# A change to a kernel

A Trainium2 kernel in Tile. Each change is traced through the code before it is run; then its result is given, and at the end why.

## The inputs

From the reference program:

~~~python
kernel_name = 'mk_decoder_postln_d1_seqx_r2_0d2d95'
~~~

The reference program's inputs, by name, type and shape:

~~~text
x: float32 [8, 512, 512]
ctx_1024: float32 [8, 512, 512]
mask_BxS2_bf1: bool [8, 512]
L0_attn_ln_w: float32 [512]
L0_attn_ln_b: float32 [512]
L0_attn_in_proj_w: float32 [512, 2048]
L0_attn_conv_w: float32 [1024, 4]
L0_attn_conv_b: float32 [1024]
L0_attn_x_proj_w: float32 [1024, 64]
L0_attn_dt_proj_w: float32 [32, 1024]
L0_attn_dt_proj_b: float32 [1024]
L0_attn_A_log: float32 [1024, 16]
L0_attn_D_param: float32 [1024]
L0_attn_out_proj_w: float32 [1024, 512]
L0_attn_res_scale: float32 [1]
L0_xattn_Wq: float32 [512, 512]
L0_xattn_bq: float32 [512]
L0_xattn_Wk: float32 [512, 512]
L0_xattn_bk: float32 [512]
L0_xattn_Wv: float32 [512, 512]
L0_xattn_bv: float32 [512]
L0_xattn_Wo: float32 [512, 512]
L0_xattn_bo: float32 [512]
L0_ffn_wg: float32 [32, 512]
L0_ffn_w1: float32 [32, 512, 512]
L0_ffn_w2: float32 [32, 512, 512]
L0_ffn_w3: float32 [32, 512, 512]
L0_ffn_sw1: float32 [512, 512]
L0_ffn_sw2: float32 [512, 512]
L0_ffn_sw3: float32 [512, 512]
~~~

## The kernel

This version passes the check below. Parts that the changes do not touch are left out, as marked.

~~~python
from contextlib import ExitStack
import concourse.bass as bass
import concourse.tile as tile
from concourse import mybir
from concourse.masks import make_identity
F32 = mybir.dt.float32
I32 = mybir.dt.int32
U8 = mybir.dt.uint8
AF = mybir.ActivationFunctionType
ALU = mybir.AluOpType
AX = mybir.AxisListType
PSUM = bass.MemoryType.PSUM
DRAM = bass.MemoryType.DRAM
P = 128
B, S, D = 8, 512, 512
DC = D // P
EPS = 1e-5
LN_EXP = "natural_log_exp_and_others"
DI = 1024
NST = 16
RANK = 32
CC = DI // P
T = 256
NT_ = T // P
NG = 4
HP = P // 2
NPB = 3
NH = 16
HD = 32
SC = S // P
E = 32
K = 4
G = 8
EG = E // G
LG = 4
N = B * S
CAP = int(1.25 * N * K / E)
SLOTS = E * CAP
CJ = CAP // P
HALF = CAP // 2
ROW = D + E + 1
def rsqrt(nc, pool, var, n, name):
    v = pool.tile([P, n], F32, tag=f"{name}v")
    nc.vector.tensor_scalar(v, var, EPS, None, ALU.add)
    r = pool.tile([P, n], F32, tag=f"{name}r")
    nc.scalar.activation(r, v, AF.Ln)
    nc.scalar.activation(r, r, AF.Exp, scale=-0.5)
    m = pool.tile([P, n], F32, tag=f"{name}m")
# ... lines 49 to 51 left out
    o = pool.tile([P, n], F32, tag=f"{name}o")
    nc.vector.tensor_tensor(o, r, m, ALU.mult)
    return o
def layernorm(nc, pool, tiles, outs, name):
    n = len(tiles)
    mv = pool.tile([P, n, 2], F32, tag=f"{name}mv")
    for j, t in enumerate(tiles):
        st = pool.tile([P, 6], F32, tag=f"{name}st")
        nc.vector.bn_stats(st, t)
        nc.vector.bn_aggr(mv[:, j, :], st)
    r = rsqrt(nc, pool, mv[:, :, 1], n, name)
    less = pool.tile([P, n], F32, tag=f"{name}less")
    nc.vector.scalar_tensor_tensor(less, mv[:, :, 0], -1.0, r, ALU.mult, ALU.mult)
    for j, (t, o) in enumerate(zip(tiles, outs)):
        nc.scalar.activation(o, t, AF.Identity, bias=less[:, j : j + 1], scale=r[:, j : j + 1])
def layers(ctx, tc, a, x1d, filld, based, xbuf):
    nc = tc.nc
    cp = ctx.enter_context(tc.tile_pool(name="l_const", bufs=1))
    sm = ctx.enter_context(tc.tile_pool(name="l_small", bufs=2))
    gm = ctx.enter_context(tc.tile_pool(name="l_gate", bufs=1))
    p1 = ctx.enter_context(tc.tile_pool(name="l_p1", bufs=1))
    p2 = ctx.enter_context(tc.tile_pool(name="l_p2", bufs=2))
    p3 = ctx.enter_context(tc.tile_pool(name="l_p3", bufs=2))
    bcp = ctx.enter_context(tc.tile_pool(name="l_bc", bufs=4))
    dp = ctx.enter_context(tc.tile_pool(name="l_dram", bufs=2, space=DRAM))
    psm = ctx.enter_context(tc.tile_pool(name="l_psm", bufs=2, space=PSUM))
    psy = ctx.enter_context(tc.tile_pool(name="l_psy", bufs=1, space=PSUM))
    pss = ctx.enter_context(tc.tile_pool(name="l_pss", bufs=2, space=PSUM))
    pso = ctx.enter_context(tc.tile_pool(name="l_pso", bufs=1, space=PSUM))
    ident = cp.tile([P, P], F32, name="l_ident")
    make_identity(nc, ident)
    twice = cp.tile([P, HP], F32, name="l_twice")
    nc.vector.tensor_tensor(twice, ident[:, 0:HP], ident[:, HP:P], ALU.add)
    def const(name, shape, src):
        t = cp.tile(shape, F32, name=f"l_{name}")
        nc.sync.dma_start(t, src)
        return t
    def rows(w):
        return w.rearrange("(c p) f -> p c f", p=P)
    lnw = const("lnw", [P, DC], a["ln_w"])
    lnb = const("lnb", [P, DC], a["ln_b"])
    cw = const("cw", [P, CC, 4], rows(a["conv_w"]))
# ... lines 94 to 97 left out
    dpar = const("dpar", [P, CC], a["D_param"])
    rs = const("rs", [P, 1], a["res_scale"].partition_broadcast(P))
    aneg = cp.tile([P, CC, 2, NST // NG, NG // 2], F32, name="l_aneg")
# ... lines 101 to 110 left out
    conv_tail = cp.tile([P, CC, 3], F32, name="l_conv_tail")
    state = cp.tile([P, CC, NST // NG, NG], F32, name="l_state")
    nothing = cp.tile([P, NG, 1], F32, name="l_nothing")
    nc.gpsimd.memset(nothing, 0.0)
    das = [cp.tile([P, NG, T + 1], F32, name=f"l_da{i}") for i in range(2)]
# ... lines 116 to 121 left out
    bo = const("bo", [P, D], a["bo"].partition_broadcast(P))
    wg = const("wg", [P, DC, E], rows(a["wg"]))
    ones = cp.tile([P, P], F32, name="l_ones")
    nc.gpsimd.memset(ones, 1.0)
    before = cp.tile([P, P], F32, name="l_before")
# ... lines 127 to 129 left out
    lower = cp.tile([P, G, G], F32, name="l_lower")
# ... lines 131 to 139 left out
    early = cp.tile([P, SC, E], F32, name="l_early")
# ... lines 141 to 143 left out
    first = cp.tile([P, SC, E], F32, name="l_first")
    nc.gpsimd.iota(
        first, pattern=[[0, SC], [CAP, E]], base=-SLOTS, channel_multiplier=0, allow_small_or_imprecise_dtypes=True
    )
    taken = cp.tile([P, SC + 1, E], F32, name="l_taken")
    nc.gpsimd.memset(taken, 0.0)
    qas, kas = [], []
    for i in range(NPB):
        qas.append(cp.tile([P, S], F32, name=f"l_qa{i}"))
        kas.append(cp.tile([P, S], F32, name=f"l_ka{i}"))
# ... lines 154 to 156 left out
    va = cp.tile([P, SC, NH // 2, 3 * HD], F32, name="l_va")
    nc.gpsimd.memset(va[:, :, :, HD : 2 * HD], 1.0)
    mu8 = p3.tile([P, D], F32, tag="row", name="mu8").bitcast(U8)[0:B, 0:S]
    nc.sync.dma_start(mu8, a["mask"])
    fl = p3.tile([P, D], F32, tag="row", name="fl")
    nc.vector.tensor_copy(fl[0:B, :], mu8)
    nc.vector.tensor_scalar(fl[0:B, :], fl[0:B, :], -1.0, 1e8, ALU.add, ALU.mult)
    nc.sync.dma_start(filld, fl[0:B, :])
    def big(tag, name):
        return p1.tile([P, SC * (ROW if tag == "s1" else D)], F32, tag=tag, name=name)
    def quad(tag, name):
        return big(tag, name)[:, 0 : DC * S].rearrange("p (c t) -> p c t", c=DC)
    zero = big("s3", "zero")[:, 0:ROW]
    nc.gpsimd.memset(zero, 0.0)
    nc.gpsimd.iota(zero.bitcast(I32)[:, D + E :], pattern=[[0, 1]], base=N, channel_multiplier=1)
    nc.sync.dma_start(based[N : N + P, :], zero[:, 0:D])
    def clear(e):
        nc.sync.dma_start(
            xbuf[e * CAP : (e + 1) * CAP, :].rearrange("(j p) d -> p j d", p=P),
            zero.unsqueeze(1).to_broadcast([P, CJ, ROW]),
        )
    def pieces():
        w_in, w_out = rows(a["in_proj_w"]), rows(a["out_proj_w"])
        xs = [w_in[:, :, 2 * q * P : 2 * (q + 1) * P] for q in range(CC // 2)]
        zs = [w_in[:, :, DI + 2 * q * P : DI + 2 * (q + 1) * P] for q in range(CC // 2)]
        outs = [w_out[:, 2 * q : 2 * q + 2, :] for q in range(CC // 2)]
        n = B * (S // T)
        order = list(xs)
        for i in range(n):
            order += (outs if i else []) + zs + (xs if i + 1 < n else [])
        order += outs
        got = None
        for src in order + [None]:
            nxt = None
            if src is not None:
                nxt = p2.tile([P, 4 * 2 * P], F32, tag="wm", name="wm").rearrange(
                    "p (c f) -> p c f", c=src.shape[1]
                )
                nc.sync.dma_start(nxt, src)
            if got is not None:
                yield got
            got = nxt
    piece = pieces()
    def load_x(b, t, f):
        f["xt"] = xt = p1.tile([P, NT_, D], F32, tag="xt", name="xt")
        nc.sync.dma_start(xt, a["x"][b, t * T : (t + 1) * T, :].rearrange("(j p) d -> p j d", p=P))
    def norm_x(f):
        xt = f["xt"]
        xs = [xt[:, j, :] for j in range(NT_)]
        layernorm(nc, sm, xs, xs, "ln1")
    def flip_x(q, f):
        if q == 0:
            f["xnT"], f["xs"] = p1.tile([P, DC, T], F32, tag="xnT", name="xnT"), {}
        xn, xnT = f["xt"], f["xnT"]
        ps = psm.tile([P, 2, T], F32, tag="mm", name="ps_t")
        for i in range(2):
            dc = 2 * q + i
            for j in range(NT_):
                nc.tensor.transpose(ps[:, i, j * P : (j + 1) * P], xn[:, j, dc * P : (dc + 1) * P], ident)
        def scaled():
            for i in range(2):
                dc = 2 * q + i
                nc.scalar.activation(
                    xnT[:, dc, :], ps[:, i, :], AF.Identity, bias=lnb[:, dc : dc + 1], scale=lnw[:, dc : dc + 1]
                )
        return scaled
    def project(f, name):
        w = next(piece)
        ps = psm.tile([P, 2, T], F32, tag="mm", name=name)
        for i in range(2):
            for dc in range(DC):
                nc.tensor.matmul(
                    ps[:, i, :],
                    w[:, dc, i * P : (i + 1) * P],
                    f["xnT"][:, dc, :],
                    start=(dc == 0),
                    stop=(dc == DC - 1),
                )
        return ps
    def convolve(t, q, f):
        c0 = 2 * q
        ps = project(f, "ps_x")
        def first_tap():
            xp = p1.tile([P, 2, T + 3], F32, tag="xp", name="xp")
            if t == 0:
                nc.gpsimd.memset(xp[:, :, 0:3], 0.0)
            else:
                nc.gpsimd.tensor_copy(xp[:, :, 0:3], conv_tail[:, c0 : c0 + 2, :])
            nc.scalar.copy(xp[:, :, 3:], ps)
            if t < S // T - 1:
                nc.gpsimd.tensor_copy(conv_tail[:, c0 : c0 + 2, :], xp[:, :, T : T + 3])
            f["xs"][q] = xs = p2.tile([P, 2, T], F32, tag="xs", name="xs", bufs=6)
            for i in range(2):
                c = c0 + i
                nc.scalar.activation(
                    xs[:, i, :], xp[:, i, 0:T], AF.Identity, bias=cb[:, c : c + 1], scale=cw[:, c, 0:1]
                )
            def other_taps():
                for i in range(2):
                    acc = xs[:, i, :]
                    for k in range(1, 4):
                        nc.vector.scalar_tensor_tensor(
                            acc, xp[:, i, k : k + T], cw[:, c0 + i, k : k + 1], acc, ALU.mult, ALU.add
                        )
            return other_taps
        return first_tap
    def gate_x(q, f):
        if q == 0:
            f["zs"] = p1.tile([P, CC, T], F32, tag="zs", name="zs")
        ps = project(f, "ps_z")
        return lambda: nc.scalar.copy(f["zs"][:, 2 * q : 2 * q + 2, :], ps) and None
    def silu(*tiles):
        for v in tiles:
            tc.keep_in_program_order(nc.scalar.activation(v, v, AF.Silu))
        tc.keep_in_program_order(nc.scalar.preload_act_table_set(LN_EXP))
    def x_proj(f):
        psd = psm.tile([P, 2, T], F32, tag="mm", name="ps_d")
        for c in range(CC):
            nc.tensor.matmul(
                psd[0:64, 0, :], w_x[:, c, :], f["xs"][c // 2][:, c % 2, :], start=(c == 0), stop=(c == CC - 1)
            )
        def spill():
            f["xd"] = xd = p1.tile([64, T], F32, tag="xd", name="xd")
            nc.scalar.copy(xd, psd[0:64, 0, :])
            f["scr"] = scr = dp.tile([2 * NST, T], F32, tag="scr", name="scr")
            nc.sync.dma_start(scr, xd[RANK : RANK + 2 * NST, :])
        return spill
    def bcast(f, g):
        got = []
        for r0 in (g * NG, NST + g * NG):
            t = bcp.tile([P, NG // 2, T], F32, tag="bc", name="bc")
            for r in range(2):
                n0 = r0 + r * NG // 2
                nc.sync.dma_start(
                    t[r * HP : (r + 1) * HP], f["scr"][n0 : n0 + NG // 2, :].partition_broadcast(HP)
                )
            got.append(t.unsqueeze(1).to_broadcast([P, 2, NG // 2, T]))
        return got
    def prepare(q, f):
        ps = psm.tile([P, 2, T], F32, tag="mm", name="ps_dt")
        for i in range(2):
            c = 2 * q + i
            nc.tensor.matmul(
                ps[:, i, :], w_dt[:, c * P : (c + 1) * P], f["xd"][0:RANK, :], start=True, stop=True
            )
        def exponentials():
            u = p1.tile([P, 2, T], F32, tag="u", name="u")
            dt = p1.tile([P, 2, T], F32, tag="dt", name="dt")
            for i in range(2):
                c = 2 * q + i
                nc.scalar.activation(u[:, i, :], ps[:, i, :], AF.Abs, bias=b_dt[:, c : c + 1])
                nc.scalar.activation(dt[:, i, :], ps[:, i, :], AF.Relu, bias=b_dt[:, c : c + 1])
            nc.scalar.activation(u, u, AF.Exp, scale=-1.0)
            l = p1.tile([P, 2, T], F32, tag="l", name="l")
            nc.scalar.activation(l, u, AF.Ln, bias=1.0)
            w = dtx = p1.tile([P, 2, T], F32, tag="dtx", name="dtx")
            nc.scalar.activation(w, u, AF.Identity, bias=1.0)
            def both():
                nc.vector.scalar_tensor_tensor(w, w, -1.0, u, ALU.add, ALU.subtract)
                nc.vector.tensor_tensor(l, l, w, ALU.subtract)
                nc.vector.tensor_tensor(dt, dt, l, ALU.add)
                nc.vector.tensor_tensor(dtx, dt, f["xs"][q], ALU.mult)
                for i in range(2):
                    c = 2 * q + i
                    nc.scalar.activation(
                        f["xs"][q][:, i, :], f["xs"][q][:, i, :], AF.Identity, scale=dpar[:, c : c + 1]
                    )
                f["ready", q] = []
                for src in (dt, dtx):
                    to = p2.tile([P, 2, 2, T], F32, tag=f"both{len(f['ready', q])}", name="both")
                    for r in range(2):
                        for j in range(2):
                            nc.sync.dma_start(to[r * HP : (r + 1) * HP, :, j, :], src[j * HP : (j + 1) * HP])
                    f["ready", q].append(to)
            return both
        return exponentials
    def decays(c, g, dt, da):
        for n in range(NG):
            j, m = n // 2, n % 2
            nc.scalar.activation(da[:, n, 1:], dt[:, c % 2, j, :], AF.Exp, scale=aneg[:, c, j, g, m : m + 1])
    def carry(t, c, g):
        last = state[:, c, g].unsqueeze(2)
        h = p3.tile([P, NG, T + 1], F32, tag="h", name="h", bufs=4)
        nc.scalar.copy(h[:, :, 0:1], last if t else nothing)
        return h
    def scan(t, c, g, dtx, bc, da, h):
        steps = h.rearrange("p (j m) t -> p j m t", j=2)[:, :, :, 1:]
        nc.vector.tensor_tensor(
            steps, dtx[:, c % 2].unsqueeze(2).to_broadcast([P, 2, NG // 2, T]), bc[0], ALU.mult
        )
        flat = h.rearrange("p n t -> p (n t)")
        nc.vector.tensor_tensor_scan(flat, da.rearrange("p n t -> p (n t)"), flat, 0.0, ALU.mult, ALU.add)
        if t < S // T - 1:
            nc.vector.tensor_copy(state[:, c, g].unsqueeze(2), h[:, :, T : T + 1])
    def collect(c, g, h, bc, py, f):
        if g == 0:
            for j in range(2):
                nc.tensor.matmul(
                    py[j * HP : (j + 1) * HP, c % 2, :],
                    ident[:, j * HP : (j + 1) * HP],
                    f["xs"][c // 2][:, c % 2, :],
                    start=(c % 2 == 0),
                    stop=False,
                )
        steps = h.rearrange("p (j m) t -> p j m t", j=2)[:, :, :, 1:]
        nc.vector.tensor_tensor(steps, steps, bc[1], ALU.mult)
        for m in range(NG // 2):
            for j in range(2):
                s = (g, m, c % 2)
                nc.tensor.matmul(
                    py[j * HP : (j + 1) * HP, c % 2, :],
                    twice,
                    h[:, j * 2 + m, 1:],
# ... lines 370 to 372 left out
    def gated(q, f, py):
        f["xs"].pop(q)
        pair = f["zs"][:, 2 * q : 2 * q + 2, :]
        nc.vector.tensor_tensor(pair, pair, py, ALU.mult)
    def twice_x(b, t, f):
        f["o"] = o = p1.tile([P, NT_, D], F32, tag="xt", name="o")
        nc.sync.dma_start(o, a["x"][b, t * T : (t + 1) * T, :].rearrange("(j p) d -> p j d", p=P))
        nc.scalar.mul(o, o, 2.0)
    def back(half, b, t, f):
        if half == 0:
            f["po"] = [psm.tile([P, D], F32, tag="mm", name="po") for j in range(NT_)]
        yg, o, pos = f["zs"], f["o"], f["po"]
        for q in range(half * CC // 4, (half + 1) * CC // 4):
            w = next(piece)
            for j in range(NT_):
                for i in range(2):
                    c = 2 * q + i
                    nc.tensor.matmul(
                        pos[j], yg[:, c, j * P : (j + 1) * P], w[:, i, :], start=(c == 0), stop=(c == CC - 1)
                    )
        if half == 0:
            return
        def norm():
            outs = [o[:, j, :] for j in range(NT_)]
            for j in range(NT_):
                nc.vector.scalar_tensor_tensor(outs[j], pos[j], rs, outs[j], ALU.mult, ALU.add)
            layernorm(nc, sm, outs, outs, "ln2")
            r0 = b * S + t * T
            nc.sync.dma_start(x1d[r0 : r0 + T, :].rearrange("(j p) d -> p j d", p=P), o)
        return norm
    loaded = {}
    def load(name):
        loaded[name] = w = p2.tile([P, DC, D], F32, tag="wa", name="wa")
        nc.sync.dma_start(w, rows(a[name]))
    def new(shape, name):
        return gm.tile([P, SC, *shape], F32, tag=name, name=name)
    def wide(t, shape):
        return t.to_broadcast([P, SC, *shape])
    def pick(b, x2t, x2T, st):
        pl = psm.tile([P, SC, E], F32, tag="mm", name="ps_l")
        for j in range(SC):
            for dc in range(DC):
                nc.tensor.matmul(
                    pl[:, j, :], x2T[:, dc, j * P : (j + 1) * P], wg[:, dc, :], start=(dc == 0), stop=(dc == DC - 1)
                )
        return lambda: choose(b, x2t, pl, st)
    def choose(b, x2t, pl, st):
        m1 = new([1], "g_m1")
        nc.vector.tensor_reduce(m1, pl, AX.X, ALU.max)
        sc = new([E], "g_sc")
        nc.vector.tensor_tensor(sc, pl, wide(m1, [E]), ALU.subtract)
        nc.scalar.activation(sc, sc, AF.Exp)
        nc.vector.tensor_reduce(m1, sc, AX.X, ALU.add)
        nc.vector.reciprocal(m1, m1)
        nc.vector.tensor_tensor(sc, sc, wide(m1, [E]), ALU.mult)
        gs = new([G], "g_gs")
        nc.vector.tensor_reduce(gs.unsqueeze(3), sc.rearrange("p j (g e) -> p j g e", g=G), AX.X, ALU.max)
        rank = new([G], "g_rank")
        square = [P, SC, G, G]
        other = gs.unsqueeze(2).to_broadcast(square)
        own = gs.unsqueeze(3).to_broadcast(square)
        eq = gm.tile(square, F32, tag="g_eq", name="g_eq")
        nc.vector.tensor_tensor(eq, other, own, ALU.is_equal)
        nc.vector.tensor_tensor(eq, eq, lower.unsqueeze(1).to_broadcast(square), ALU.mult)
        gt = gm.tile(square, F32, tag="g_gt", name="g_gt")
        nc.vector.tensor_tensor(gt, other, own, ALU.is_gt)
        nc.vector.tensor_tensor(gt, gt, eq, ALU.add)
        nc.vector.tensor_reduce(rank.unsqueeze(3), gt, AX.X, ALU.add)
        nc.vector.tensor_scalar(rank, rank, float(LG), None, ALU.is_lt)
        kept = rank.unsqueeze(3).to_broadcast([P, SC, G, EG])
        work = new([E], "g_work")
        w4 = work.rearrange("p j (g e) -> p j g e", g=G)
        nc.vector.tensor_tensor(w4, sc.rearrange("p j (g e) -> p j g e", g=G), kept, ALU.mult)
        nc.vector.tensor_scalar(rank, rank, -1.0, None, ALU.add)
        nc.vector.tensor_tensor(w4, w4, kept, ALU.add)
        picked = []
        w = new([K], "g_w")
        for k in range(K):
            nc.vector.tensor_reduce(w[:, :, k : k + 1], work, AX.X, ALU.max)
            oh = gm.tile([P, SC, E], F32, tag=f"g_oh{k}", name="g_oh")
            nc.vector.tensor_tensor(
                oh, work, wide(w[:, :, k : k + 1], [E]), ALU.is_equal
            )
            nc.vector.tensor_tensor(oh, oh, early, ALU.mult)
            m2 = new([1], "g_m2")
            nc.vector.tensor_reduce(m2, oh, AX.X, ALU.max)
# ... lines 459 to 476 left out
    def place(picked, any_, st):
        flat = any_.rearrange("p j e -> p (j e)")
        pbn = psm.tile([P, 2, SC * E], F32, tag="mm", name="ps_b")
        pb, pn = pbn[:, 0, :], pbn[:, 1, :]
        nc.tensor.matmul(pb, before, flat, start=True, stop=True)
        nc.tensor.matmul(pn, ones, flat, start=True, stop=True)
        return lambda: locate(picked, pb, pn, st)
    def locate(picked, pb, pn, st):
        for j in range(SC):
            nc.vector.tensor_tensor(taken[:, j + 1, :], taken[:, j, :], pn[:, j * E : (j + 1) * E], ALU.add)
        pos = new([E], "g_sc")
# ... lines 488 to 499 left out
        st["dest"] = dest = gm.tile([P, SC, K], I32, tag="g_dest", name="dest")
        nc.vector.tensor_scalar(dest, ds_, float(SLOTS), None, ALU.add)
    def send(j, st):
        for k in range(K):
            put = nc.gpsimd.indirect_dma_start(
                out=xbuf,
                out_offset=bass.IndirectOffsetOnAxis(ap=st["dest"][:, j, k : k + 1], axis=0),
                in_=st["x2t"][:, j, :],
                in_offset=None,
                bounds_check=SLOTS - 1,
                oob_is_err=False,
            )
            tc.declare_no_dep(put.ins, group="slots", reason="other slots")
            tc.add_to_no_dep_group("slots", put.ins)
    def units(b):
        st = {}
        todo = []
        def unit(weight):
            return lambda fn: todo.append((weight, fn, False))
        @unit(0)
        def _():
            load("Wv")
            st["cT"] = cT = quad("s2", "cT")
            nc.sync.dma_start(cT, rows(a["ctx"][b]))
            st["mk"] = mk = p1.tile([P, S], U8, tag="mk", name="mk")
            nc.sync.dma_start(mk, a["mask"][b : b + 1, :].to_broadcast([P, S]))
            st["x1T"] = quad("s1", "x1T")
        def fetch(j):
            st["xr", j] = xr = p2.tile([P, D], F32, tag="xr", name="xr")
            nc.sync.dma_start(xr, x1d[b * S + j * P : b * S + (j + 1) * P, :])
        def flip(j):
            xr = st.pop(("xr", j))
            if j + 1 < SC:
                fetch(j + 1)
            ps = psm.tile([P, DC, P], F32, tag="mm", name="ps_tr")
            for dc in range(DC):
                nc.tensor.transpose(ps[:, dc, :], xr[:, dc * P : (dc + 1) * P], ident)
            return lambda: nc.scalar.copy(st["x1T"][:, :, j * P : (j + 1) * P], ps) and None
        def dense(lhs, rhs):
            ps = psm.tile([P, S], F32, tag="mm", name="ps_p")
            for dc in range(DC):
                nc.tensor.matmul(ps, lhs(dc), rhs(dc), start=(dc == 0), stop=(dc == DC - 1))
            return ps
        def values(pc):
            if pc == 0:
                load("Wk")
            w, cT = loaded["Wv"], st["cT"]
            ps = dense(lambda dc: cT[:, dc, pc * P : (pc + 1) * P], lambda dc: w[:, dc, :])
            return lambda: nc.scalar.copy(
                va[:, pc].rearrange("p i (j d) -> p i j d", d=HD)[:, :, 0:3:2, :],
                ps.rearrange("p (i j d) -> p i j d", j=2, d=HD),
            ) and None
        def keys(oc):
            if oc == 0:
                load("Wq")
                st["kT"] = quad("s4", "kT")
            w, cT = loaded["Wk"], st["cT"]
            ps = dense(lambda dc: w[:, dc, oc * P : (oc + 1) * P], lambda dc: cT[:, dc, :])
            return lambda: nc.vector.scalar_tensor_tensor(
                st["kT"][:, oc, :], ps, bk[:, oc : oc + 1], st["mk"], ALU.add, ALU.mult
            ) and None
        def queries(oc):
            if oc == 0:
                load("Wo")
                st["qT"] = quad("s3", "qT")
            w, x1T = loaded["Wq"], st["x1T"]
            ps = dense(lambda dc: w[:, dc, oc * P : (oc + 1) * P], lambda dc: x1T[:, dc, :])
            return lambda: nc.scalar.activation(
                st["qT"][:, oc, :], ps, AF.Identity, bias=bq[:, oc : oc + 1], scale=HD**-0.5
            ) and None
        def spread(i):
            n = (b * NH // 2 + i) % NPB
            st[i] = qa, ka = qas[n], kas[n]
            for j in range(2):
                r0, r1 = (i % 2) * 2 * HD + j * HD, j * 2 * HD
                nc.sync.dma_start(qa[r1 : r1 + HD, :], st["qT"][r0 : r0 + HD, i // 2, :])
                nc.sync.dma_start(ka[r1 : r1 + HD, :], st["kT"][r0 : r0 + HD, i // 2, :])
                nc.sync.dma_start(ka[r1 + HD : r1 + HD + 1, :], filld[b : b + 1, :])
        def maximum(i, lt):
            qa, ka = st[i]
            if lt == 0:
                st["mx", i] = p2.tile([P, SC, 2], F32, tag="mx", name="mx")
            ps = pss.tile([P, 2, S], F32, tag="sc", name="ps_s")
            for j in range(2):
                r = slice(j * 2 * HD, j * 2 * HD + HD + 1)
                nc.tensor.matmul(ps[:, j, :], qa[r, lt * P : (lt + 1) * P], ka[r, :], start=True, stop=True)
            mx = st["mx", i]
            return lambda: nc.vector.tensor_reduce(mx[:, lt, :].unsqueeze(2), ps, AX.X, ALU.max) and None
        def negate(i):
            mx = st.pop(("mx", i))
            pm = psm.tile([P, S], F32, tag="mm", name="ps_m")
            for lt in range(SC):
                nc.tensor.transpose(pm[0:2, lt * P : (lt + 1) * P], mx[:, lt, :], ident)
            def put():
                nm = p3.tile([P, D], F32, tag="row", name="nm")
                nc.scalar.mul(nm[0:2, :], pm[0:2, :], -1.0)
                for j in range(2):
                    r0 = j * 2 * HD + HD + 1
                    nc.sync.dma_start(st[i][0][r0 : r0 + 1, :], nm[j : j + 1, :])
            return put
        def weigh(i, kc):
            qa, ka = st[i]
            ps = pss.tile([P, 2, S], F32, tag="sc", name="ps_t")
            for j in range(2):
                r = slice(j * 2 * HD, j * 2 * HD + HD + 2)
                nc.tensor.matmul(ps[:, j, :], ka[r, kc * P : (kc + 1) * P], qa[r, :], start=True, stop=True)
            def exponentials():
                st["eT", i, kc] = eT = p2.tile([P, 2, S], F32, tag="eT", name="eT")
                nc.scalar.activation(eT, ps, AF.Exp)
            return exponentials
        def gather(i, kc):
            if kc == 0:
                st["po"] = pso.tile([P, S], F32, tag="po", name="po")
# ... lines 613 to 625 left out
            def split():
                raw = p3.tile([P, D], F32, tag="row", name="raw")
                nc.scalar.copy(raw, po)
                if i % 2 == 0:
                    st["total"] = p1.tile([P, S], F32, tag="total", name="total")
                attT, total, oc = st["attT"], st["total"], i // 2
                for j in range(2):
                    r0, r1 = (0, HD) if j == 0 else (3 * HD, 2 * HD)
                    to = slice((i % 2) * 2 * HD + j * HD, (i % 2) * 2 * HD + (j + 1) * HD)
                    nc.sync.dma_start(attT[to, oc, :], raw[r0 : r0 + HD, :])
                    nc.sync.dma_start(total[to, :], raw[r1 : r1 + HD, :])
            return split
        def divide(oc):
            attT, total = st["attT"], st["total"]
            r = p3.tile([P, D], F32, tag="row", name="r")
            nc.scalar.activation(r, total, AF.Ln)
            nc.scalar.activation(r, r, AF.Exp, scale=-1.0)
            nc.vector.tensor_tensor(total, total, r, ALU.mult)
            nc.vector.scalar_tensor_tensor(total, total, -2.0, r, ALU.add, ALU.mult)
            nc.vector.scalar_tensor_tensor(
                attT[:, oc, :], attT[:, oc, :], -1.0, total, ALU.mult, ALU.mult
            )
        def output(lt):
            if lt == 0:
                st["x2t"] = big("s1", "x2t").rearrange("p (j r) -> p j r", j=SC)
                st["x2"] = [st["x2t"][:, j, 0:D] for j in range(SC)]
            xr = st.pop(("xr", lt))
            if lt + 1 < SC:
                fetch(lt + 1)
            w, attT = loaded["Wo"], st["attT"]
            pp = dense(lambda dc: attT[:, dc, lt * P : (lt + 1) * P], lambda dc: w[:, dc, :])
            def add_up():
                nc.vector.tensor_tensor(xr, pp, xr, ALU.add)
                nc.vector.tensor_tensor(st["x2"][lt], xr, bo, ALU.add)
                if lt == SC - 1:
                    layernorm(nc, sm, st["x2"], st["x2"], "ln3")
            return add_up
        def flip2(j):
            if j == 0:
                load("sw3")
                st["x2T"] = quad("s4", "x2T")
            ps = psm.tile([P, DC, P], F32, tag="mm", name="ps_tr")
            for dc in range(DC):
                nc.tensor.transpose(ps[:, dc, :], st["x2"][j][:, dc * P : (dc + 1) * P], ident)
            return lambda: nc.scalar.copy(st["x2T"][:, :, j * P : (j + 1) * P], ps) and None
        def hidden(name, ic):
            x2T = st["x2T"]
            if name == "sw1" and ic == 0:
                st["hT"] = quad("s3", "hT")
            if name == "sw3" and ic == 0:
                load("sw2")
            w, hT = loaded[name], st["hT"]
            ps = dense(lambda dc: w[:, dc, ic * P : (ic + 1) * P], lambda dc: x2T[:, dc, :])
            def use():
                if name == "sw3":
                    nc.vector.tensor_tensor(hT[:, ic, :], hT[:, ic, :], ps, ALU.mult)
                    return
                nc.scalar.copy(hT[:, ic, :], ps)
                if ic == DC - 1:
                    silu(hT)
            return use
        def shared(j):
            w, hT = loaded["sw2"], st["hT"]
            pz = dense(lambda dc: hT[:, dc, j * P : (j + 1) * P], lambda dc: w[:, dc, :])
            def out():
                z = p3.tile([P, D], F32, tag="row", name="z")
                nc.vector.tensor_tensor(z, pz, st["x2"][j], ALU.add)
                r0 = b * S + j * P
                nc.sync.dma_start(based[r0 : r0 + P, :], z)
            return out
        def add(weight, fn, *args, dry=False):
            todo.append((weight, lambda: fn(*args), dry))
        for j in range(SC):
            add(3.4, values, j)
        for j in range(DC):
            add(3.4, keys, j)
            if j == 2:
                add(0, fetch, 0)
        for j in range(SC):
            add(0.5, flip, j)
        for j in range(DC):
            add(3.4, queries, j, dry=(j == 0))
        add(0, spread, 0)
        add(0, spread, 1)
        pairs, ahead = NH // 2, SC + 2
        late = []
        def max_at(m):
            if late:
                add(0.4, negate, late.pop())
            if m < pairs * SC:
                add(0.9, maximum, m // SC, m % SC)
                if m % SC == SC - 1:
                    late.append(m // SC)
        for m in range(ahead):
            max_at(m)
        add(0, load, "sw1")
        for n in range(pairs * SC + 4):
            i, k = n // SC, n % SC
            if k == 0 and i + 2 < pairs:
                add(0, spread, i + 2)
            max_at(n + ahead)
            if i < pairs:
                add(0.9, weigh, i, k)
            if 0 < n <= pairs * SC:
                add(0.9, gather, (n - 1) // SC, (n - 1) % SC)
            if n > 3 and (n - 3) % (2 * SC) == 0:
                add(0, divide, (n - 3) // (2 * SC) - 1, dry=(n > pairs * SC))
        add(0, fetch, 0)
        for lt in range(SC):
            add(3.4, output, lt)
        for j in range(SC):
            add(0.5, flip2, j, dry=(j == 0))
        for ic in range(DC):
            add(3.4, hidden, "sw1", ic, dry=(ic == 0))
            if ic == 0:
                add(1.5, lambda: pick(b, st["x2t"], st["x2T"], st))
        for ic in range(DC):
            add(3.4, hidden, "sw3", ic)
            if ic == (2 if b == B - 1 else 3):
                add(0.5, lambda: place(*st["picked"], st))
        sends = [(0, send, j, st) for j in range(SC)]
        if b == B - 1:
            for part in sends:
                add(*part)
        for j in range(SC):
            add(3.4, shared, j, dry=(j == 0))
            if b < B - 1:
                add(*sends[j])
        return todo
    load("Wo")
    rep = p3.tile([P, D], F32, tag="row", name="rep")
    psb = psm.tile([P, D], F32, tag="mm", name="ps_bo")
    for dc in range(DC):
# ... lines 759 to 761 left out
        )
    nc.vector.tensor_tensor(bo, bo, psb, ALU.add)
    chunks = [(b, t) for b in range(B) for t in range(S // T)]
    steps = [(q, g, i) for q in range(CC // 2) for g in range(NST // NG) for i in range(2)]
    left = []
    def settle():
        got = [part() for part in left]
        left[:] = [x for x in got if x]
    def dry():
        while left:
            settle()
    def do(fn, *args, first=False):
        if first:
            dry()
        rest = fn(*args)
        settle()
        if rest:
            left.append(rest)
    def work(k):
        front = 6.9 if k in (1, 2) else 3.4 if 3 <= k < 7 or k in (12, 15, 18, 21, 24) else 1.0 if k in (11, 26) else 0.0
        return 1.2 + front
    f = {}
    load_x(0, 0, f)
    norm_x(f)
    for q in range(DC // 2):
        do(flip_x, q, f)
    for q in range(CC // 2):
        do(convolve, 0, q, f, first=(q == 0))
    dry()
    silu(*f["xs"].values())
    do(x_proj, f)
    dry()
    do(prepare, 0, f)
    dry()
    bc, n = bcast(f, 0), 0
    decays(0, 0, f["ready", 0][0], das[0])
    old, side = None, []
    for i, (b, t) in enumerate(chunks):
        nf = {}
        after = chunks[i + 1] if i + 1 < len(chunks) else None
        if t == 0 and b:
            side, spent = units(b - 1), 0.0
            own = [work(k) for k in range(len(steps))] * 2
            whole = sum(own) + sum(x[0] for x in side)
        py = None
        for k, (q, g, ci) in enumerate(steps):
            if ci == 0:
                if (q, g) != (CC // 2 - 1, NST // NG - 1):
                    bcn = bcast(f, (g + 1) % (NST // NG))
                else:
                    bcn = bcast(nf, 0) if after else None
            h = carry(t, 2 * q + ci, g)
            if k + 1 < len(steps) or after:
                nq, ng, ni = steps[(k + 1) % len(steps)]
                decays(2 * nq + ni, ng, (f if k + 1 < len(steps) else nf)["ready", nq][0], das[(n + 1) % 2])
            scan(t, 2 * q + ci, g, f["ready", q][1], bc, das[n % 2], h)
            n += 1
            if k % 8 == 0:
                if k:
                    gated(q - 1, f, py)
                elif old:
                    gated(CC // 2 - 1, old[2], old[3])
                py = psy.tile([P, 2, T], F32, tag="py", name="py")
            if k == 0 and old:
                twice_x(*old[:3])
            if k in (1, 2) and old:
                do(back, k - 1, *old[:3], first=True)
            if 3 <= k < 7:
                do(gate_x, k - 3, f, first=(k == 3))
            if k == 7:
                dry()
                silu(f["zs"])
            if k % 8 == 3:
                if q + 1 < CC // 2:
                    do(prepare, q + 1, f)
                elif after:
                    do(prepare, 0, nf)
            if after:
                if k == 5:
                    load_x(*after, nf)
                if k == 9:
                    norm_x(nf)
                if k == 11:
                    for j in range(DC // 2):
                        do(flip_x, j, nf)
                if k in (12, 15, 18, 21):
                    do(convolve, after[1], (k - 12) // 3, nf, first=(k == 12))
                if k == 23:
                    dry()
                    silu(*nf["xs"].values())
                if k == 24:
                    do(x_proj, nf)
            if side and (k >= 3 or t and k == 0):
                at = t * len(steps) + k + 1
                while side and spent + sum(own[:at]) <= whole * at / len(own):
                    w, fn, alone = side.pop(0)
                    spent += w
                    do(fn, first=alone)
            settle()
            collect(2 * q + ci, g, h, bc, py, f)
            if ci == 1:
                bc = bcn
            if i < 2 and k % 2:
                clear(i * E // 2 + k // 2)
        while t and side:
            _, fn, alone = side.pop(0)
            do(fn, first=alone)
        old = (b, t, f, py)
        f = nf
    gated(CC // 2 - 1, old[2], old[3])
    twice_x(*old[:3])
    for j in range(2):
        do(back, j, *old[:3], first=True)
    dry()
    for _, fn, alone in units(B - 1):
        do(fn, first=alone)
    dry()
def experts(ctx, tc, a, xbuf, based):
    nc = tc.nc
    cp = ctx.enter_context(tc.tile_pool(name="e_const", bufs=1))
    wp = ctx.enter_context(tc.tile_pool(name="e_w", bufs=2))
    p2 = ctx.enter_context(tc.tile_pool(name="e_p2", bufs=2))
    psh = ctx.enter_context(tc.tile_pool(name="e_psh", bufs=4, space=PSUM))
    pst = ctx.enter_context(tc.tile_pool(name="e_pst", bufs=2, space=PSUM))
    pso = ctx.enter_context(tc.tile_pool(name="e_pso", bufs=2, space=PSUM))
    ident = cp.tile([P, P], F32, name="e_ident")
    make_identity(nc, ident)
    def load(e):
        got = []
        xe = p2.tile([P, CJ, ROW], F32, tag="xe", name="xe")
        nc.sync.dma_start(xe, xbuf[e * CAP : (e + 1) * CAP, :].rearrange("(j p) d -> p j d", p=P))
        got.append(xe)
        for n in ("w1", "w3", "w2"):
            w = wp.tile([P, DC, D], F32, tag=n, name=n)
            nc.sync.dma_start(w, a[n][e].rearrange("(c p) f -> p c f", p=P))
            got.append(w)
        return got
    nxt = load(0)
    for e in range(E):
        xe, w1, w3, w2 = nxt
        nxt = load(e + 1) if e + 1 < E else None
        xT = p2.tile([P, DC, CAP], F32, tag="xT", name="xT")
        for j in range(CJ):
            ps = pst.tile([P, D], F32, tag="tr", name="ps_t")
# ... lines 906 to 908 left out
        hT = p2.tile([P, DC, CAP], F32, tag="hT", name="hT")
        for ic in range(DC):
            for hf in range(2):
                cols = slice(hf * HALF, (hf + 1) * HALF)
                p_1 = psh.tile([P, HALF], F32, tag="h", name="ps_h1")
# ... lines 914 to 917 left out
                p_3 = psh.tile([P, HALF], F32, tag="h", name="ps_h3")
# ... lines 919 to 924 left out
        for j in range(CJ):
            po = pso.tile([P, D], F32, tag="po", name="po")
# ... lines 927 to 930 left out
            y = p2.tile([P, D], F32, tag="y", name="y", bufs=2 * CJ)
# ... lines 932 to 940 left out
def finish(ctx, tc, based, out):
    nc = tc.nc
    sm = ctx.enter_context(tc.tile_pool(name="c_small", bufs=4))
    pp = ctx.enter_context(tc.tile_pool(name="c_p", bufs=4))
    tc.keep_in_program_order(nc.scalar.preload_act_table_set(LN_EXP))
    for i in range(B):
        rows = slice(i * S, (i + 1) * S)
        acc = pp.tile([P, SC, D], F32, tag="acc", name="acc")
        nc.sync.dma_start(acc, based[rows, :].rearrange("(j p) d -> p j d", p=P))
        o = pp.tile([P, SC, D], F32, tag="o", name="o")
        layernorm(nc, sm, [acc[:, j, :] for j in range(SC)], [o[:, j, :] for j in range(SC)], "ln4")
        nc.scalar.dma_start(out[rows, :].rearrange("(j p) d -> p j d", p=P), o)
def program(tc, a, out):
    nc = tc.nc
    with tc.tile_pool(name="dram", bufs=1, space=DRAM) as dram:
        x1d = dram.tile([N, D], F32, name="x1d")
        filld = dram.tile([B, S], F32, name="filld")
        based = dram.tile([N + P, D], F32, name="based")
        xbuf = dram.tile([SLOTS, ROW], F32, name="xbuf")
# ... lines 960 to 966 left out
def kernel(**inputs):
# ... lines 968 to 971 left out
    def cols(v):
        return v.reshape(-1, P).T
# ... lines 974 to 981 left out
    for name, v in inputs.items():
# ... lines 983 to 985 left out
        args[short] = nc.dram_tensor(f"in_{short}", v.shape, mybir.dt.from_np(v.dtype), kind="ExternalInput").ap()
    out = nc.dram_tensor("out", (N, D), F32, kind="ExternalOutput").ap()
# ... lines 988 to 992 left out
~~~

## The check

Each version is built for the chip and then run in the instruction-level simulator with its race detector on. The run must end, and the outputs must be finite and agree with the reference within bounds. A version can fail by a data race, a semaphore race, a deadlock, NaN or inf, wrong values, a read of memory that it has not written, or a refusal by the build. The simulator fills memory that was never written with NaN and refuses most reads of bytes that still belong to an earlier tile. Tile gives a tile its slot at its first write; tiles of one tag take their slots in the order in which the code first writes them, while other ready work may be reordered; a deadlock over slots is found when the kernel is built. The race detector takes semaphore waits and drains, with what follows from them, as order. Queue order serves between TensorE's matmuls and transposes, except in the row-tile case below; on another engine it does not order a compute instruction's write after an earlier compute instruction's read, whatever the distance. It also counts as data races, when nothing orders them, two engines on one PSUM bank and 32-partition quadrant, reads included; two matmuls from different row tiles of one tiling mode into one bank and quadrant; and two Pool instructions in which different Q7 cores both read or both write the same 16 partitions, the cores being counted from each operand's start partition. A wait on an engine's compute instruction covers its earlier compute instructions. Most reads of SBUF or PSUM bytes last written under another tensor's name are refused, padding included.

## Change 1, to the kernel above

~~~diff
--- before.py
+++ after.py
@@ -175,6 +175,11 @@
             xbuf[e * CAP : (e + 1) * CAP, :].rearrange("(j p) d -> p j d", p=P),
             zero.unsqueeze(1).to_broadcast([P, CJ, ROW]),
         )
+    def add_to(out, in_):
+        nc.gpsimd.dma_start(out=out, in_=in_, accum_op=ALU.add)
+    def one_more(out, in_, then):
+        add_to(out, in_)
+        return then
     def pieces():
         w_in, w_out = rows(a["in_proj_w"]), rows(a["out_proj_w"])
         xs = [w_in[:, :, 2 * q * P : 2 * (q + 1) * P] for q in range(CC // 2)]
@@ -238,27 +243,24 @@
         ps = project(f, "ps_x")
         def first_tap():
             xp = p1.tile([P, 2, T + 3], F32, tag="xp", name="xp")
-            if t == 0:
-                nc.gpsimd.memset(xp[:, :, 0:3], 0.0)
-            else:
-                nc.gpsimd.tensor_copy(xp[:, :, 0:3], conv_tail[:, c0 : c0 + 2, :])
+            nc.scalar.copy(xp[:, :, 0:3], conv_tail[:, c0 : c0 + 2, :] if t else nothing[:, 0:2, :].to_broadcast([P, 2, 3]))
             nc.scalar.copy(xp[:, :, 3:], ps)
             if t < S // T - 1:
-                nc.gpsimd.tensor_copy(conv_tail[:, c0 : c0 + 2, :], xp[:, :, T : T + 3])
+                nc.scalar.copy(conv_tail[:, c0 : c0 + 2, :], xp[:, :, T : T + 3])
             f["xs"][q] = xs = p2.tile([P, 2, T], F32, tag="xs", name="xs", bufs=6)
             for i in range(2):
                 c = c0 + i
                 nc.scalar.activation(
                     xs[:, i, :], xp[:, i, 0:T], AF.Identity, bias=cb[:, c : c + 1], scale=cw[:, c, 0:1]
                 )
-            def other_taps():
-                for i in range(2):
-                    acc = xs[:, i, :]
-                    for k in range(1, 4):
-                        nc.vector.scalar_tensor_tensor(
-                            acc, xp[:, i, k : k + T], cw[:, c0 + i, k : k + 1], acc, ALU.mult, ALU.add
-                        )
-            return other_taps
+            return lambda: tap(1, xp, xs)
+        def tap(k, xp, xs):
+            more = p2.tile([P, 2, T], F32, tag="tap", name="tap")
+            for i in range(2):
+                nc.scalar.mul(more[:, i, :], xp[:, i, k : k + T], cw[:, c0 + i, k : k + 1])
+            add_to(xs, more)
+            if k < 3:
+                return lambda: tap(k + 1, xp, xs)
         return first_tap
     def gate_x(q, f):
         if q == 0:
@@ -307,28 +309,27 @@
                 nc.scalar.activation(u[:, i, :], ps[:, i, :], AF.Abs, bias=b_dt[:, c : c + 1])
                 nc.scalar.activation(dt[:, i, :], ps[:, i, :], AF.Relu, bias=b_dt[:, c : c + 1])
             nc.scalar.activation(u, u, AF.Exp, scale=-1.0)
-            l = p1.tile([P, 2, T], F32, tag="l", name="l")
+            l = p2.tile([P, 2, T], F32, tag="tap", name="l")
             nc.scalar.activation(l, u, AF.Ln, bias=1.0)
-            w = dtx = p1.tile([P, 2, T], F32, tag="dtx", name="dtx")
+            w = p1.tile([P, 2, T], F32, tag="w", name="w")
             nc.scalar.activation(w, u, AF.Identity, bias=1.0)
-            def both():
-                nc.vector.scalar_tensor_tensor(w, w, -1.0, u, ALU.add, ALU.subtract)
-                nc.vector.tensor_tensor(l, l, w, ALU.subtract)
-                nc.vector.tensor_tensor(dt, dt, l, ALU.add)
-                nc.vector.tensor_tensor(dtx, dt, f["xs"][q], ALU.mult)
-                for i in range(2):
-                    c = 2 * q + i
-                    nc.scalar.activation(
-                        f["xs"][q][:, i, :], f["xs"][q][:, i, :], AF.Identity, scale=dpar[:, c : c + 1]
-                    )
-                f["ready", q] = []
-                for src in (dt, dtx):
-                    to = p2.tile([P, 2, 2, T], F32, tag=f"both{len(f['ready', q])}", name="both")
-                    for r in range(2):
-                        for j in range(2):
-                            nc.sync.dma_start(to[r * HP : (r + 1) * HP, :, j, :], src[j * HP : (j + 1) * HP])
-                    f["ready", q].append(to)
-            return both
+            nc.scalar.activation(w, w, AF.Identity, scale=-1.0, bias=1.0)
+            add_to(w, u)
+            return lambda: one_more(w, l, lambda: one_more(w, dt, lambda: both(w, u)))
+        def both(dt, dtx):
+            nc.vector.tensor_tensor(dtx, dt, f["xs"][q], ALU.mult)
+            for i in range(2):
+                c = 2 * q + i
+                nc.scalar.activation(
+                    f["xs"][q][:, i, :], f["xs"][q][:, i, :], AF.Identity, scale=dpar[:, c : c + 1]
+                )
+            f["ready", q] = []
+            for src in (dt, dtx):
+                to = p2.tile([P, 2, 2, T], F32, tag=f"both{len(f['ready', q])}", name="both")
+                for r in range(2):
+                    for j in range(2):
+                        nc.sync.dma_start(to[r * HP : (r + 1) * HP, :, j, :], src[j * HP : (j + 1) * HP])
+                f["ready", q].append(to)
         return exponentials
     def decays(c, g, dt, da):
         for n in range(NG):
@@ -374,12 +375,9 @@
         f["xs"].pop(q)
         pair = f["zs"][:, 2 * q : 2 * q + 2, :]
         nc.vector.tensor_tensor(pair, pair, py, ALU.mult)
-    def twice_x(b, t, f):
-        f["o"] = o = p1.tile([P, NT_, D], F32, tag="xt", name="o")
-        nc.sync.dma_start(o, a["x"][b, t * T : (t + 1) * T, :].rearrange("(j p) d -> p j d", p=P))
-        nc.scalar.mul(o, o, 2.0)
     def back(half, b, t, f):
         if half == 0:
+            f["o"] = p1.tile([P, NT_, D], F32, tag="xt", name="o")
             f["po"] = [psm.tile([P, D], F32, tag="mm", name="po") for j in range(NT_)]
         yg, o, pos = f["zs"], f["o"], f["po"]
         for q in range(half * CC // 4, (half + 1) * CC // 4):
@@ -392,14 +390,18 @@
                     )
         if half == 0:
             return
+        x = a["x"][b, t * T : (t + 1) * T, :].rearrange("(j p) d -> p j d", p=P)
+        def scaled():
+            for j in range(NT_):
+                nc.scalar.mul(o[:, j, :], pos[j], rs)
+            add_to(o, x)
+            return lambda: one_more(o, x, norm)
         def norm():
             outs = [o[:, j, :] for j in range(NT_)]
-            for j in range(NT_):
-                nc.vector.scalar_tensor_tensor(outs[j], pos[j], rs, outs[j], ALU.mult, ALU.add)
             layernorm(nc, sm, outs, outs, "ln2")
             r0 = b * S + t * T
             nc.sync.dma_start(x1d[r0 : r0 + T, :].rearrange("(j p) d -> p j d", p=P), o)
-        return norm
+        return scaled
     loaded = {}
     def load(name):
         loaded[name] = w = p2.tile([P, DC, D], F32, tag="wa", name="wa")
@@ -431,10 +433,11 @@
         square = [P, SC, G, G]
         other = gs.unsqueeze(2).to_broadcast(square)
         own = gs.unsqueeze(3).to_broadcast(square)
-        eq = gm.tile(square, F32, tag="g_eq", name="g_eq")
+        eq, gt = p3.tile([P, D], F32, tag="row", name="g_eq").rearrange(
+            "p (n j g h) -> n p j g h", n=2, j=SC, g=G
+        )
         nc.vector.tensor_tensor(eq, other, own, ALU.is_equal)
         nc.vector.tensor_tensor(eq, eq, lower.unsqueeze(1).to_broadcast(square), ALU.mult)
-        gt = gm.tile(square, F32, tag="g_gt", name="g_gt")
         nc.vector.tensor_tensor(gt, other, own, ALU.is_gt)
         nc.vector.tensor_tensor(gt, gt, eq, ALU.add)
         nc.vector.tensor_reduce(rank.unsqueeze(3), gt, AX.X, ALU.add)
@@ -524,9 +527,11 @@
             st["mk"] = mk = p1.tile([P, S], U8, tag="mk", name="mk")
             nc.sync.dma_start(mk, a["mask"][b : b + 1, :].to_broadcast([P, S]))
             st["x1T"] = quad("s1", "x1T")
-        def fetch(j):
+        def fetch(j, more=None):
             st["xr", j] = xr = p2.tile([P, D], F32, tag="xr", name="xr")
             nc.sync.dma_start(xr, x1d[b * S + j * P : b * S + (j + 1) * P, :])
+            if more is not None:
+                add_to(xr, more)
         def flip(j):
             xr = st.pop(("xr", j))
             if j + 1 < SC:
@@ -651,12 +656,11 @@
                 st["x2"] = [st["x2t"][:, j, 0:D] for j in range(SC)]
             xr = st.pop(("xr", lt))
             if lt + 1 < SC:
-                fetch(lt + 1)
+                fetch(lt + 1, bo)
             w, attT = loaded["Wo"], st["attT"]
             pp = dense(lambda dc: attT[:, dc, lt * P : (lt + 1) * P], lambda dc: w[:, dc, :])
             def add_up():
-                nc.vector.tensor_tensor(xr, pp, xr, ALU.add)
-                nc.vector.tensor_tensor(st["x2"][lt], xr, bo, ALU.add)
+                nc.vector.tensor_tensor(st["x2"][lt], pp, xr, ALU.add)
                 if lt == SC - 1:
                     layernorm(nc, sm, st["x2"], st["x2"], "ln3")
             return add_up
@@ -730,7 +734,7 @@
                 add(0.9, gather, (n - 1) // SC, (n - 1) % SC)
             if n > 3 and (n - 3) % (2 * SC) == 0:
                 add(0, divide, (n - 3) // (2 * SC) - 1, dry=(n > pairs * SC))
-        add(0, fetch, 0)
+        add(0, fetch, 0, bo)
         for lt in range(SC):
             add(3.4, output, lt)
         for j in range(SC):
@@ -778,7 +782,7 @@
         if rest:
             left.append(rest)
     def work(k):
-        front = 6.9 if k in (1, 2) else 3.4 if 3 <= k < 7 or k in (12, 15, 18, 21, 24) else 1.0 if k in (11, 26) else 0.0
+        front = 6.9 if k in (1, 2) else 3.4 if 3 <= k < 7 or k in (10, 13, 16, 19, 24) else 1.0 if k % 8 in (1, 3) else 0.0
         return 1.2 + front
     f = {}
     load_x(0, 0, f)
@@ -786,7 +790,7 @@
     for q in range(DC // 2):
         do(flip_x, q, f)
     for q in range(CC // 2):
-        do(convolve, 0, q, f, first=(q == 0))
+        do(convolve, 0, q, f, first=True)
     dry()
     silu(*f["xs"].values())
     do(x_proj, f)
@@ -822,8 +826,6 @@
                 elif old:
                     gated(CC // 2 - 1, old[2], old[3])
                 py = psy.tile([P, 2, T], F32, tag="py", name="py")
-            if k == 0 and old:
-                twice_x(*old[:3])
             if k in (1, 2) and old:
                 do(back, k - 1, *old[:3], first=True)
             if 3 <= k < 7:
@@ -839,13 +841,13 @@
             if after:
                 if k == 5:
                     load_x(*after, nf)
+                if k == 7:
+                    norm_x(nf)
                 if k == 9:
-                    norm_x(nf)
-                if k == 11:
                     for j in range(DC // 2):
                         do(flip_x, j, nf)
-                if k in (12, 15, 18, 21):
-                    do(convolve, after[1], (k - 12) // 3, nf, first=(k == 12))
+                if k in (10, 13, 16, 19):
+                    do(convolve, after[1], (k - 10) // 3, nf, first=(k == 10))
                 if k == 23:
                     dry()
                     silu(*nf["xs"].values())
@@ -869,7 +871,6 @@
         old = (b, t, f, py)
         f = nf
     gated(CC // 2 - 1, old[2], old[3])
-    twice_x(*old[:3])
     for j in range(2):
         do(back, j, *old[:3], first=True)
     dry()
~~~

### Trace

1. The hunks in order.
- `add_to` and `one_more`: accumulating DMA on the GpSimd queue.
- `convolve`: halo copies move to ScalarE; taps 1 to 3 become `nc.scalar.mul` into `p2` tag `tap`, then `add_to(xs, more)`, one tap per `settle`.
- `prepare`: `l` moves to tag `tap`; new `p1` tag `w`; tags `l` and `dtx` go; sums by `add_to`; `both(w, u)` runs three settles after `exponentials`.
- `twice_x` goes; `back` makes `o` (tag `xt`); `scaled` writes it and adds `x` twice by DMA.
- `choose`: `eq`, `gt` become halves of one `row` tile.
- `fetch` gains `add_to(xr, bo)`; `add_up` loses one add.
- `work` weights; prologue `convolve` always `first=True`.
- Main loop: `norm_x` at k=7, `flip_x` at 9, `convolve` at 10, 13, 16, 19.

2. Operands. The Trainium skill, DMA: Bandwidth & Descriptors, ties accumulate to GpSimd, denies DMA any PSUM route, and warns that an accumulate loses data beside another access to the same bytes unless the earlier DMA is waited for. All `add_to` operands (`xs`, `more`, `w`, `u`, `l`, `dt`, `o`, `x`, `xr`, `bo`) are SBUF or DRAM and fp32. Successive adds target one tile, so Tile tracks them as writes after writes and places semaphores; no `declare_no_dep` covers them. `pos[j]` is read by ScalarE, which may read PSUM. `nothing[:, 0:2, :]` is [P,2,1], set by `memset(nothing, 0.0)`, broadcast to [P,2,3].

3. Values. After the change `w = 1-(1+u)`; adding `u` gives `-((1+u)-1-u)`, the negated old correction; adding `l` and `dt` gives the old `dt`. `both(w, u)` overwrites `u` with `dtx`, after its read by `add_to(w, u)`. `o = rs*pos + x + x` and `x2 = pp + (xr + bo)` match up to rounding. `eq` and `gt` need 2·4·8·8 = 512 = D elements, each half written before it is read.

4. How chains advance. `do` runs `fn`, settles the existing `left`, then appends its own rest. Every k ends in one `settle()`. A part added at step k therefore runs at the end of k at the latest, and each successor one step later at the latest. Chunks 0 and 1 have `side` empty, so there only the main loop's own `do` calls make a part run earlier.

5. Is `f["ready", q+1]` in time? `prepare` at k=3: `exponentials` at end of 3, add `l` at end of 4, add `dt` at 5, `both` at 6. With `do(gate_x)` settles it is earlier. The first use is `decays` at k=7, for step 8. For k=11: ends of 11, 12, then `do(convolve)` at 13 and end of 13; use at k=15. For k=27: `both` at end of 30, `decays` on `nf["ready", 0]` at k=31. All in time, the last with nothing to spare.

6. Is `xp` (one slot) free? `convolve` at k=10: `first_tap` at end of 10, tap 1 at 11 (inside `do(prepare)`), tap 2 at end of 11, tap 3 at end of 12. The next `first_tap` is at end of 13. For 13: taps at 14, 15, 16, with the extra settle in `do(convolve)` at 16, so tap 3 runs before `first_tap` at end of 16. For 16: taps at 17, 18, then `do(prepare)` at 19; `first_tap` at end of 19. For 19: taps at 20, 21, 22, then `dry()` at 23 before `silu`. No `xp` is written before the last read of the former one.

7. Tag `tap`, two slots. `more` is read by the `add_to` right after its write. `l` lives one settle. At k=11: tap 1, then in the end settle `left` = [tap 2, exponentials]: `more`, `l`; at 12: `more` (tap 3) takes the slot of tap 2's `more`, then `l` is read. At k=19: `left` = [exponentials, first_tap]: `l`; at 20 `l` is read before tap 1. At most two are live.

8. Tag `xs`, `bufs=6`. `convolve` now starts at k=10. `f["xs"][q]` is last read by `collect` at g=0, i=1, that is k=8q+1, and by `both`. At k=10: f holds 2, 3 live (0 done at k=1, 1 at k=9); nf adds 0 at 10, 1 at 13, 2 at 16 (five live), f's 2 ends at k=17, nf 3 at 19. Six slots suffice. With slots taken in rotation, nf's q reuses the tile six back: nf0, nf1 follow dead tiles, nf2 follows f0, nf3 follows f1, both finished.

9. Tag `xt`, one slot. `o` is first written in `scaled`: `back` half 1 at k=2, `scaled` at end of 2. At k=3, `do(gate_x, first=True)` calls `dry()`, which runs the second add and `norm`, including the store to `x1d`. `load_x` writes the next `xt` at k=5; `flip_x` reads it last at k=9; the next `o` comes at k=2 of the next chunk. The order is serial. After the loop, `dry()` follows the two `back` calls.

10. Tag `mm`, two slots. `pos[0..1]` hold both from k=1 until `scaled` at end of k=2, as they held until `norm` before. Side units run only under `k >= 3 or t and k == 0`, and `first=True` at k=1 dries them. `flip_x` at k=9: the second `do` settles the first `scaled`, end of step the second; `convolve` at 10 dries first. At k=19 `ps_dt` and `ps_x` are two live tiles, plus a side unit, whose matmuls wait on `ps_dt`: its reader `exponentials` runs in the settle of `do(convolve)`. This corrects step 7: `l` is written there, and read at the end settle of 19, before any new `tap` tile. The old code had `prepare` and `convolve` apart, so the pair is new; in order the tiles are `ps_dt`, `ps_x`, side `ps`, each released by work that waits on no later `mm` tile. At k=11 `ps_x` was read at end of 10. No cycle forms.

11. `xnT` (one slot): f's last reader is `gate_x` at k=6; the new write is at k=9. `x1d` readers: `units(b-1)` starts at t=0; `fetch 0` comes after seven weighted units, at k≥3, after `dry()` emitted `norm`. `norm_x` at k=7 follows `silu`, which ends with `preload_act_table_set(LN_EXP)`.

12. Tag `row`, two slots. The `g_eq` tile is written and last read inside `choose`, on VectorE. Other `row` tiles (`nm`, `raw`, `r`, `z`) also live within one call. `bo` is finished by `tensor_tensor(bo, bo, psb)` before any `fetch`. Tag `xr`: `add_up(lt)` is emitted in the settle of `do(output, lt+1)` at the latest, after `fetch(lt+2)` is emitted. That fetch's load and its add wait for the slot on the Sync and GpSimd queues; `add_up(lt)` needs `pp` and VectorE. The `dense` matmuls of lt+1 do not read `xr`, so `add_up(lt)` is not held by them.

13. Space per partition. Added: `tap` 2×2048, `w` 2048 = 6144 bytes. Removed: `l` 2048, `dtx` 2048, `g_eq` 1024, `g_gt` 1024 = 6144 bytes. The total is unchanged.

14. Removed GpSimd halo copies take no wait with them that Tile does not regenerate for the ScalarE copies. The rest of `choose`, `collect` and `gather` is left out and not judged.

15. No certain fault was found. The riskiest new access is the chain of accumulating DMAs into `w` ahead of `decays` at k=31; the `settle()` at the end of k=30 emits `both` in time. A remaining risk is how the builder and detector treat SBUF-to-SBUF accumulates. The version should pass.

Verdict before the run: it passes the check (chance of passing: 77 in 100).

### Result

The version produced NaN or inf.

~~~text
NonfiniteError: ps_m_3151 has 256 nan elements, 25%
~~~

## Trying a fix

The message finds 256 NaN in the 1024 elements of `pm[0:2, :]`: one transposed 2 by 128 block. `do` runs `fn` before `settle()`. `maximum(0, 3)` defers its reduce, and `negate(0)`, next in `todo`, transposes `mx[:, 3, :]` first. A step's end formerly separated them: at k=18 the allowance was 45.59, between 45.5 (start of `maximum(0, 3)`) and 46.4 (`negate`). The new line in `work` makes own weights 87.8 per chunk; k=18 allows 45.375, k=19 46.5, so both run at k=19 in fresh, NaN-filled memory. `units(B - 1)` always had this adjacency. A repair can put a settle between them for any weights. Queueing `maximum(1, 0)` before `negate(0)` does so at every place; restoring weights would only hide it.

~~~diff
--- before.py
+++ after.py
@@ -715,10 +715,10 @@
         late = []
         def max_at(m):
+            if m < pairs * SC:
+                add(0.9, maximum, m // SC, m % SC)
             if late:
                 add(0.4, negate, late.pop())
-            if m < pairs * SC:
-                add(0.9, maximum, m // SC, m % SC)
-                if m % SC == SC - 1:
-                    late.append(m // SC)
+            if m < pairs * SC and m % SC == SC - 1:
+                late.append(m // SC)
         for m in range(ahead):
             max_at(m)
~~~

The settle inside `do(maximum, 1, 0)` emits the last reduce of pair 0 before `negate(0)` transposes it, whatever the weights. Later pairs keep at least one unit between. `mx` has two slots, enough for pairs i and i+1, and `negate(i)` still precedes `weigh(i, 0)` by about two rounds. Space and total weights stay. The remaining risk is a later fault that the NaN hid, in the `bo` accumulates or the shared `row` tile; the build and the convolution chains already got through. Chance of passing: 80 in 100.

The patched version passed the check.

The run bears out the order of emission as the fault: with only `max_at` changed, the check passes (not run on a chip). The patch cures it, in the side units and in the tail `units(B - 1)` alike. It adds no `dry()`; the added order is `negate` after the next pair's first `maximum`. Nothing of the change is given up, and its other hunks passed together, not one by one.

## Why change 1 failed

A deferred part is emitted only by a later settle, so a unit that reads it in its own body needs a settle after the deferring unit. The rule comes from `do`; a read emitted before its write gets no wait for it. Before the change the `settle()` at the end of k=18 protected the read in the main loop.

In the tail `units(B - 1)` the kernel before the change had the same misorder with no settle between. There the slot likely held old finite maxima; why that read was not refused is not shown.

A chip can be harmed too (not run): whatever bytes the slot holds become the shift before `AF.Exp` for queries 384 to 511 of the first head pair. The shift cancels in `divide` only while the exponentials neither overflow nor vanish.

The trace in hindsight. Step 1 listed "`work` weights", and no later step visited that hunk.

Step 4 stated the deciding fact: "`do` runs `fn`, settles the existing `left`, then appends its own rest". It was applied to the `convolve`, `prepare`, `back` and `output` chains, but not to `maximum` and `negate`. Listing the adjacent units in `units` and evaluating `spent + sum(own[:at]) <= whole * at / len(own)` with both sets of weights would have shown the pair.

Step 15's "The version should pass" is therefore false. The accumulating DMAs into `w` that it named as riskiest are unchanged in the patched version, which passed. The counts in steps 5, 6 and 13 hold. Step 7 is wrong about k=19: `l` is written in the settle of `do(convolve)`, as step 10 corrects; this has no part in the failure.

To carry over. When a change alters the weights that decide in which step queued units are emitted, find each adjacent pair where the first defers a write and the second reads it at once, and recompute whether a `settle()` or `dry()` still falls between them.
